# A change to a kernel

A Trainium2 kernel in raw Bass. Each change is traced through the code before it is run; then its result is given, and at the end why.

## The inputs

From the reference program:

~~~python
kernel_name = 'mk_conv_preact_d2_conv_nchw1024_r4_456f6f'
~~~

The reference program's inputs, by name, type and shape:

~~~text
x: float32 [16, 256, 32, 32]
L0_conv_W1: float32 [8, 16, 256]
L0_conv_b1: float32 [8, 16]
L0_conv_W2: float32 [8, 256, 16]
L0_conv_b2: float32 [8, 256]
L0_conv_Wg: float32 [8, 256]
L0_conv_bg: float32 [8]
L1_conv_in_proj_w: float32 [768, 256]
L1_conv_in_proj_b: float32 [768]
L1_conv_dw_w: float32 [256, 1, 3]
L1_conv_dw_b: float32 [256]
L1_conv_dbc_w: float32 [34, 256]
L1_conv_dbc_b: float32 [34]
L1_conv_A_log: float32 [2, 8]
L1_conv_Dparam: float32 [2]
L1_conv_mobius: float32 [2, 4]
L1_conv_out_proj_w: float32 [256, 256]
L1_conv_out_proj_b: float32 [256]
~~~

## The kernel

This version passes the check below. Parts that the changes do not touch are left out, as marked.

~~~python
import numpy as np
from contextlib import ExitStack
import concourse.bass as bass
from concourse import mybir
F32 = mybir.dt.float32
U32 = mybir.dt.uint32
ALU = mybir.AluOpType
ACT = mybir.ActivationFunctionType
AX = mybir.AxisListType
P = 128
B, C, IMG = 16, 256, 32
N = IMG * IMG
CT = C // P
H, S = 2, 8
E, R = 8, 16
NB = 2
PH = B // NB
NT = N // P
L = 16
CPT = P // L
NC = N // L
K1 = 1 + 2 * S
ROW = NB * (P + K1)
Q = NB * NT
HALF = 512
EPS = 1e-5
SEG, CUM, TOT = 0, Q * L, Q * L + Q
EEW = TOT + Q * CPT
# ... lines 29 to 36 left out
PRM_P, PRM_A, PRM_B, PRM_BIAS, PRM_W = 0, 2, 4, 6, 12
# ... lines 38 to 42 left out
    part = dict(
        ident=r == c, after=same & (r > c), upto=same & (r <= c), ones=np.ones((P, P)),
        group=((r // 8) == (c // 8)) / 8.0, before=c < r, notbefore=c >= r,
        fromstart=(r % L) <= c[:, :L], chunk=(r // L) == c[:, :CPT], causal=same & (c >= r),
        diag=(r % L) == c[:, :L],
        gridcol=np.concatenate([gx.reshape(NT, P).T, gy.reshape(NT, P).T], 1))
    table = np.concatenate([part[k].astype(np.float32) for k in CONST_WIDTHS], 1)
    return np.ascontiguousarray(table)
def build(nc, x_d, w1g_d, b1g_d, w2_d, b2_d, inw_d, inb_d, dww_d, dwb_d, dbcw_d, dbcb_d, alog_d,
          dpar_d, mob_d, outw_d, outb_d, const_d, out_d):
    with ExitStack() as ctx:
        def sb(name, width, dt=F32):
            return ctx.enter_context(nc.sbuf_tensor(name, [P, width], dt))
        def sem(name):
            return ctx.enter_context(nc.semaphore(name))
        def v(tensor, off, *dims, parts=P, p0=0):
            width = tensor.shape[1]
            assert off + sum(st_ * (n_ - 1) for st_, n_ in dims) < width if isinstance(off, int) else True, (tensor.name, off, dims)
            return bass.AP(tensor, p0 * width + off, [[width, parts]] + [list(d) for d in dims])
        xt_d = nc.dram_tensor("xt_scratch", [H * N, ROW], F32)
        yt_d = nc.dram_tensor("yt_scratch", [H * N, NB * P], F32)
        cd_d = nc.dram_tensor("cd_scratch", [H * N, S * NB], F32)
        cst = sb("cst", CONST_W)
        inw = sb("inw", CT * 3 * C)
        outw = sb("outw", CT * C)
        dbcw = sb("dbcw", CT * H * K1)
        small = sb("small", 96)
        xb = [sb("xb0", NB * CT * N), sb("xb1", NB * CT * N)]
        wsc = sb("wsc", NB * CT * 2 * C)
        xs = sb("xs", CT * (N + 2))
        xf = sb("xf", CT * N)
        stage = sb("stage", NT * H * ROW)
        xp = sb("xp", H * NT * ROW)
        crow = sb("crow", H * NT * L * S * NB)
        big = sb("big", S * EEW + S * Q * L)
# ... lines 78 to 86 left out
        ch = sb("ch", 4 * 2 * P)
        gt = sb("gt", NB * CT * N)
        rs = sb("rs", NB * CT * N)
        prm = sb("prm", B * PRM_W)
        pcur = sb("pcur", 2 * NB * PRM_W)
        idx = sb("idx", H * NT, U32)
        W_OFF = S * EEW
        INB, DWW, DWB, OUTB, DBCB, ANEG, DPAR, MOB = 0, 6, 12, 14, 16, 50, 66, 68
        pj = [ctx.enter_context(nc.psum_tensor(f"pj{i}", [P, HALF], F32)) for i in range(4)]
        tp = [ctx.enter_context(nc.psum_tensor(f"tp{i}", [P, HALF], F32)) for i in range(2)]
        sg = ctx.enter_context(nc.psum_tensor("sg", [P, HALF], F32))
        st = ctx.enter_context(nc.psum_tensor("st", [P, HALF], F32))
        def const(name, *dims, off=0, parts=P):
            width = CONST_WIDTHS[name]
            return v(cst, CONST_AT[name] + off, *(dims or ((1, width),)), parts=parts)
        weights_in = sem("weights_in")
        x_in = [[sem(f"x_in{par}{b}") for b in range(NB)] for par in range(2)]
        out_stored = [[sem(f"out_stored{par}{b}") for b in range(NB)] for par in range(2)]
        rows_scattered = sem("rows_scattered")
        rows_in = sem("rows_in")
        c_stored = sem("c_stored")
        crow_in = sem("crow_in")
        y_stored = sem("y_stored")
        y_gathered = sem("y_gathered")
        stats_done = sem("stats_done")
        stats_done_a = sem("stats_done_a")
        setup_v = sem("setup_v")
        setup_a = sem("setup_a")
        setup_p = sem("setup_p")
        setup_g = sem("setup_g")
# ... lines 117 to 130 stand in the diff
        sp_a = sem("sp_a")
        r_ready = sem("r_ready")
        sg_full = sem("sg_full")
# ... lines 134 to 137 left out
        m_step = sem("m_step")
        mblk_ready = sem("mblk_ready")
        st_full = sem("st_full")
# ... lines 141 to 154 stand in the diff
            eng.wait_ge(semaphore, value)
        def first(i):
            return isinstance(i, int) and i == 0
        def last_phase(i):
            return isinstance(i, int) and i == PH - 1
# ... lines 160 to 165 left out
        def x_view(par, b, ct, off=0, n=N):
            return v(xb[par], (b * CT + ct) * N + off, (1, n))
        x_dram = x_d.rearrange("b (t p) n -> p b t n", p=P)
        out_dram = out_d.rearrange("b (t p) n -> p b t n", p=P)
        block = ctx.enter_context(nc.Block())
        @block.sync
        def _(sp):
# ... lines 173 to 195 left out
            sp.dma_start(v(xp, 272, (1, 136), parts=1), b1g_d).then_inc(weights_in, 16)
            sp.dma_start(v(xp, 408, (1, C)), w2_d).then_inc(weights_in, 16)
            sp.dma_start(v(xp, 664, (1, C), parts=E), b2_d).then_inc(weights_in, 16)
            for i in range(2, PH + 2):
                sp.wait_ge(stats_done, i - 1)
                sp.wait_ge(stats_done_a, i - 1)
                for b in range(NB):
                    load_x(i % PH, i % 2, b)
            def load_rows(i):
                sp.wait_ge(rows_scattered, 256 * (i + 1))
                if first(i):
                    sp.wait_ge(params_ready, 1)
                else:
# ... lines 209 to 222 stand in the diff
                    sp.dma_start(bass.AP(yt_d, h * N * NB * P, [[NB * P, P], [P * NB * P, NT], [1, NB * P]]),
# ... lines 224 to 239 stand in the diff
                cycle(t * 2 + 2, 0, t + 1, True)
            for i in range(PH - 3, PH):
                cycle(i, i % 2, i // 2, i < PH - 2)
            for par in range(2):
                for b in range(NB):
                    sp.wait_ge(out_stored[par][b], 16 * (PH // 2))
        @block.gpsimd
        def _(pool):
            pool.wait_ge(params_ready, 1)
            def hold(semaphore, value):
                if isinstance(value, int) and value <= 0:
# ... lines 251 to 275 stand in the diff
                        k = h * NT + nt
# ... lines 277 to 294 stand in the diff
                        last = nc.gpsimd.tensor_tensor(
                            v(big, W_OFF + (s * Q + b * NT) * L, (L, NT), (1, L)),
# ... lines 297 to 323 stand in the diff
            def did(ins):
                ins.then_inc(setup_a, 1)
            act.wait_ge(weights_in, 16 * 16)
            did(nc.scalar.activation(v(small, ANEG, (1, 16)), v(small, ANEG, (1, 16)), ACT.Exp))
# ... lines 328 to 330 left out
            for k in range(4):
                last = nc.scalar.copy(v(crow, k * HALF, (1, HALF)), pj[k][:, :])
            did(last)
            for i in range(PH):
                act.wait_ge(x_in[i % 2][1], 16 * (i // 2 + 1))
# ... lines 336 to 339 left out
                nc.scalar.activation(v(gt, N, (1, N)), src, ACT.Square, accum_out=v(rs, 408 + i, (1, 1))).then_inc(stats_done_a, 1)
# ... lines 341 to 343 left out
            did(nc.scalar.activation(v(bc8, 0, (1, E), parts=B), v(bc8, 0, (1, E), parts=B), ACT.Exp,
                                     bias=v(bc8, 140, (1, 1), parts=B), accum_out=v(bc8, 141, (1, 1), parts=B)))
            act.wait_ge(setup_p, P_EXPERT)
            did(nc.scalar.activation(v(dts, 96, (1, 32)), v(tp[1], 0, (1, 32)), ACT.Exp, scale=-1.0))
            act.wait_ge(setup_v, V_VAR2)
            did(nc.scalar.activation(v(dts, 0, (1, 32)), v(dts, 0, (1, 32)), ACT.Sqrt))
# ... lines 350 to 365 stand in the diff
                    nc.scalar.activation(v(xf, ot * N, (1, N)), v(xf, ot * N, (1, N)), ACT.Silu,
                                         bias=v(small, DWB + ot, (1, 1))).then_inc(xf_ready, 1)
            def softplus(i):
# ... lines 369 to 372 left out
            def decays(i, h):
                act.wait_ge(sg_full, i * H + h + 1)
                if h == 0:
                    wait(act, y_full, i * Y_U)
                else:
                    act.wait_ge(w_ready, i * H + h)
                    act.wait_ge(hs_ready, (i * H + h) * NB * S)
                for s in range(S):
# ... lines 381 to 417 stand in the diff
                        act.wait_ge(o_full, i * O_U + k + 1)
                        nc.scalar.activation(v(rs, (b * CT + ot) * N + nt * HALF, (1, HALF)), pj[k % 4][:, :], ACT.Silu,
                                             bias=v(small, OUTB + ot, (1, 1))).then_inc(o_drained, 1)
# ... lines 421 to 444 stand in the diff
            n = [0]
            def link(ins):
                n[0] += 1
# ... lines 448 to 510 left out
                nc.vector.scalar_tensor_tensor(v(mblk, 2 * (N - P), (1, P)), span(lo, hi), mine, const("before"), ALU.is_le, ALU.mult, accum_out=count(2))
# ... lines 512 to 527 left out
            U = CT * B
            MEAN, SQ, T = 1024, 1024 + U, 1024 + 2 * U
# ... lines 530 to 598 left out
            nc.vector.tensor_copy(per_image(PRM_B), v(dts, 192, (B, CT), (1, B)))
            dve.wait_ge(setup_p, 6)
            link(nc.vector.tensor_tensor(v(prm, PRM_BIAS, (1, 6), (PRM_W, B)), v(tp[1], 0, (B, 6), (1, B)),
                                         v(small, INB, (1, 6), (0, B)), ALU.add))
            nc.vector.memset(v(m16, 0, (1, 1)), 0.0).then_inc(params_ready, 1)
# ... lines 604 to 610 stand in the diff
            def convolve(i, b):
                for ot in range(CT):
                    step = (i * NB + b) * CT * 3 + ot * 3
                    dve.wait_ge(a_drained, i * A_U + b * 4 + ot * 2 + 2)
                    wait(dve, x_full, (i * NB + b) * NT)
                    dst = v(xf, ot * N, (1, N))
                    tap = lambda k: v(xs, ot * (N + 2) + k, (1, N))
                    wt = lambda k: v(small, DWW + ot * 3 + k, (1, 1))
                    nc.vector.tensor_scalar(dst, tap(0), wt(0), None, ALU.mult).then_inc(conv_step, 1)
# ... lines 620 to 635 stand in the diff
            def part(h, off):
                return h * NT * ROW + NB * P + off
            def softplus(i):
# ... lines 639 to 641 left out
                wait(dve, sg_full, i * H)
                for h in range(H):
                    raw = v(xp, part(h, 0), (1, NB), (ROW, NT))
                    last = nc.vector.scalar_tensor_tensor(v(dts, AXO + h * Q, (NT, NB), (1, NT)), raw, -1.0, raw, ALU.mult, ALU.max)
                last.then_inc(sp_v, 1)
# ... lines 647 to 703 left out
            def token_weights(i, h):
# ... lines 705 to 707 left out
                nc.vector.tensor_tensor(W, W, v(bc8, DB, (1, S), (S, Q), (0, L)), ALU.mult).then_inc(m_step, 1)
                dve.wait_ge(m_step, ih * 3 + 1)
                nc.vector.tensor_reduce(m16[:, :], v(big, W_OFF, (1, Q * L), (Q * L, S)), AX.X, ALU.add).then_inc(m_step, 1)
                dve.wait_ge(m_step, ih * 3 + 2)
                nc.vector.scalar_tensor_tensor(v(m16, 0, (L, Q), (1, L)), const("diag", (0, Q), (1, L)),
                                               v(small, DPAR + h, (1, 1)), v(m16, 0, (L, Q), (1, L)),
                                               ALU.mult, ALU.add).then_inc(m_step, 1)
                dve.wait_ge(m_step, ih * 3 + 3)
# ... lines 716 to 740 stand in the diff
                    dve.wait_ge(o_drained, i * O_U + b * 4 + ot * 2 + 2)
                    nc.vector.tensor_tensor(x_view(par, b, ot), x_view(par, b, ot), v(rs, (b * CT + ot) * N, (1, N)),
                                            ALU.add).then_inc(out_ready, 1)
            def cycle(i, par, half):
                more = not last_phase(i)
# ... lines 746 to 777 stand in the diff
            U = CT * B
            MEAN, T = 1024, 1024 + 2 * U
            pe.wait_ge(weights_in, 16 * 16)
            pe.wait_ge(setup_v, V_DIAG)
            for k in range(4):
                last = nc.tensor.matmul(pj[k][:, :], const("ones"), v(big, k * HALF, (1, HALF)), start=True, stop=True)
            last.then_inc(setup_g, 1)
            pe.wait_ge(setup_v, V_STATS)
            nc.tensor.matmul(v(tp[0], 0, (1, 2 * U)), const("group"), v(rs, MEAN, (1, 2 * U)), start=True, stop=True).then_inc(setup_p, 1)
# ... lines 787 to 804 left out
            for ot in range(6):
                for ct in range(CT):
                    last = nc.tensor.matmul(v(tp[1], ot * B, (1, B)), v(inw, ct * 3 * C + ot * P, (1, P)),
# ... lines 808 to 810 left out
            def pj_slot(k, own, own_base, before):
                if k < 4:
                    if before:
                        wait(pe, before[0], before[1] - 3 + k)
                else:
                    pe.wait_ge(own, own_base + k - 3)
                return pj[k % 4]
            def tp_slot(k, own, own_base, before):
                if k < 2:
                    if before:
                        wait(pe, before[0], before[1] - 1 + k)
# ... lines 822 to 836 stand in the diff
                    o = tp_slot(nt, x_drained, i * X_U + b * NT, before)
                    tile = lambda ct: v(xf, ct * N + nt * P, (1, P))
                    for ct in range(CT):
                        nc.tensor.transpose(v(o, ct * P, (1, P)), tile(ct), const("ident"))
                    for ct in range(CT):
                        last = nc.tensor.matmul(v(o, 2 * P, (1, H * K1)), tile(ct), v(dbcw, ct * H * K1, (1, H * K1)),
                                                start=(ct == 0), stop=(ct == CT - 1))
                    last.then_inc(x_full, 1)
            def segments(i, h):
                wait(pe, ee_ready, i * H + h)
                nc.tensor.matmul(v(sg, SEG, (1, Q * L)), const("after"), v(rseg, h * Q * L, (1, Q * L)), start=True, stop=True)
# ... lines 848 to 852 left out
            def chunk_sums(i, h, b):
                wait(pe, hs_ready, ((i * H + h) * NB + b) * S)
                pe.wait_ge(blk_ready, (i * H + h) * 2 + 1)
                for g in range(NT):
                    last = nc.tensor.matmul(v(st, g * CPT * S, (1, CPT * S)), x_rows(h, b, g),
                                            v(bblk, (b * NT + g) * CPT * S, (1, CPT * S)), start=True, stop=True)
                last.then_inc(st_full, 1)
            def turn(i, h, k, before):
                b, gp = divmod(k, 4)
                o = tp_slot(k, t_drained, i * T_U + h * 8, before)
                if gp == 0:
                    pe.wait_ge(blk_ready, (i * H + h) * 2 + 2)
                    pe.wait_ge(hs_ready, ((i * H + h) * NB + b + 1) * S)
                nc.tensor.transpose(v(o, 0, (1, P)), v(cblk, (b * NT + 2 * gp) * CPT * S, (1, P)), const("ident"))
                nc.tensor.transpose(v(o, P, (1, P)), v(hs, (b * (NC + 1) + 2 * gp * CPT) * S, (1, P)), const("ident")).then_inc(t_full, 1)
            def result(i, h, k, before):
                b, gp = divmod(k, 4)
                u = h * 8 + k
                if gp == 0:
                    pj_slot(2 * b + 1, None, None, before)
                    pe.wait_ge(mblk_ready, i * H + h + 1)
                pe.wait_ge(t_drained, i * T_U + u + 1)
                for e in range(2):
                    g = 2 * gp + e
                    d = v(pj[2 * b + e], gp * P, (1, P))
                    nc.tensor.matmul(d, v(mblk, (b * NT + g) * P, (1, P)), x_rows(h, b, g), start=True, stop=False)
                    half_rows = dict(parts=64, p0=64 * e)
                    last = nc.tensor.matmul(d, v(ch, (u % CH) * 2 * P, (1, P), **half_rows),
# ... lines 881 to 906 stand in the diff
                    last.then_inc(y_full, 1)
            def output(i, before):
# ... lines 909 to 915 stand in the diff
                                                v(gt, (b * CT + h) * N + nt * HALF, (1, HALF)), start=(h == 0), stop=(h == CT - 1))
# ... lines 917 to 951 stand in the diff
V_STATS = 63
V_VAR1 = 67
# ... lines 954 to 979 left out
        inw=by_tile(w[L1 + "in_proj_w"].T),
# ... lines 981 to 1001 left out
~~~

## The check

Each version is built for the chip and then run in the instruction-level simulator with its race detector on. The run must end, and the outputs must be finite and agree with the reference within bounds. A version can fail by a data race, a semaphore race, a deadlock, NaN or inf, wrong values, a read of memory that it has not written, or a refusal by the build. The simulator fills memory that was never written with NaN and refuses most reads of bytes that still belong to an earlier tile.

## Change 1, to the kernel above

~~~diff
--- before.py
+++ after.py
@@ -117,14 +117,17 @@
         params_ready = sem("params_ready")
         pcur_ready = sem("pcur_ready")
         wa_ready = sem("wa_ready")
-        wc_ready = sem("wc_ready")
+        wg_ready = sem("wg_ready")
+        wr_ready = sem("wr_ready")
         a_full, a_drained = sem("a_full"), sem("a_drained")
         g_full, g_drained = sem("g_full"), sem("g_drained")
+        e_full, e_drained = sem("e_full"), sem("e_drained")
         o_full, o_drained = sem("o_full"), sem("o_drained")
         r_drained = sem("r_drained")
         x_full, x_drained = sem("x_full"), sem("x_drained")
         t_full, t_drained = sem("t_full"), sem("t_drained")
         y_full, y_drained = sem("y_full"), sem("y_drained")
+        stage_ready = sem("stage_ready")
         conv_step = sem("conv_step")
         xf_ready = sem("xf_ready")
         sp_v = sem("sp_v")
@@ -141,14 +144,14 @@
         hs_ready = sem("hs_ready")
         ch_used = sem("ch_used")
         g_ready = sem("g_ready")
-        z_half = sem("z_half")
         z_ready = sem("z_ready")
         x1_ready = sem("x1_ready")
         out_ready = sem("out_ready")
         pool_passed = sem("pool_passed")
-        A_U, R_U, G_U, O_U = NB * 4, H * NB * 2, NB * 8, NB * 4
+        A_U, R_U, G_U, E_U, O_U = NB * 4, H * NB * 2, NB * 4, NB * 4, NB * 4
         X_U, T_U, Y_U = NB * NT, H * NB * NT // 2, NB * H * 2
         CH = 4
+        AHEAD = 2
         def wait(eng, semaphore, value):
             if isinstance(value, int) and value <= 0:
                 return
@@ -209,14 +212,22 @@
                     sp.wait_ge(ch_used, T_U * i)
                 sp.dma_start(v(xp, 0, (ROW, H * NT), (1, ROW)),
                              bass.AP(xt_d, 0, [[ROW, P], [P * ROW, H * NT], [1, ROW]])).then_inc(rows_in, 16)
+            def store_c(i):
                 sp.wait_ge(rows_in, 16 * (i + 1))
                 sp.dma_start(bass.AP(cd_d, 0, [[S * NB, P], [P * S * NB, H * NT], [1, S * NB]]),
                              v(xp, NB * (P + 1 + S), (ROW, H * NT), (1, S * NB))).then_inc(c_stored, 16)
+            def load_c(i):
                 sp.wait_ge(c_stored, 16 * (i + 1))
-                for c in range(CPT):
-                    run = L * S * NB
-                    sp.dma_start(v(crow, 0, (run, H * NT), (1, run), parts=L, p0=c * L),
-                                 bass.AP(cd_d, c * run, [[0, L], [CPT * run, H * NT], [1, run]])).then_inc(crow_in, 16)
+                run = L * S * NB
+                for h in range(H):
+                    for c in range(CPT):
+                        sp.dma_start(v(crow, h * NT * run, (run, NT), (1, run), parts=L, p0=c * L),
+                                     bass.AP(cd_d, (h * NT * CPT + c) * run, [[0, L], [CPT * run, NT], [1, run]])).then_inc(crow_in, 16)
+            def store_out(i, par, b):
+                sp.wait_ge(out_ready, (i * NB + b + 1) * CT)
+                at = i * NB + b
+                dst = out_dram[:, at:at + 1] if isinstance(at, int) else out_dram[:, bass.ds(at, 1)]
+                sp.dma_start(dst, v(xb[par], b * CT * N, (CT * N, 1), (N, CT), (1, N))).then_inc(out_stored[par][b], 16)
             def cycle(i, par, half, more):
                 for h in range(H):
                     sp.wait_ge(r_drained, i * R_U + (h + 1) * 4)
@@ -224,16 +235,19 @@
                                  v(rs, h * NT * NB * P, (NB * P, NT), (1, NB * P))).then_inc(y_stored, 16)
                 if not last_phase(i):
                     load_rows(i + 1)
-                for b in range(NB):
-                    sp.wait_ge(out_ready, (i * NB + b + 1) * CT)
-                    at = i * NB + b
-                    dst = out_dram[:, at:at + 1] if isinstance(at, int) else out_dram[:, bass.ds(at, 1)]
-                    sp.dma_start(dst, v(xb[par], b * CT * N, (CT * N, 1), (N, CT), (1, N))).then_inc(out_stored[par][b], 16)
+                store_out(i, par, 0)
+                if not last_phase(i):
+                    store_c(i + 1)
+                store_out(i, par, 1)
+                if not last_phase(i):
+                    load_c(i + 1)
                 if more:
                     for b in range(NB):
                         sp.wait_ge(out_stored[par][b], 16 * (half + 1))
                         load_x(i + 2, par, b)
             load_rows(0)
+            store_c(0)
+            load_c(0)
             cycle(0, 0, 0, True)
             with sp.Fori(0, (PH - 4) // 2) as t:
                 cycle(t * 2 + 1, 1, t, True)
@@ -251,25 +265,26 @@
                     return
                 pool.wait_ge(semaphore, value)
                 pool.sem_inc(pool_passed, 1)
-            def scaled(i, par, b, col, n, ready):
+            def scaled(par, b, slot, col, ready):
                 for ct in range(CT):
-                    last = nc.gpsimd.tensor_scalar(v(wsc, (b * CT + ct) * 2 * C, (1, n)), v(inw, ct * 3 * C + col, (1, n)),
+                    last = nc.gpsimd.tensor_scalar(v(wsc, (b * CT + ct) * 2 * C + slot * C, (1, C)), v(inw, ct * 3 * C + col, (1, C)),
                                                    v(pcur, (par * NB + b) * PRM_W + PRM_P + ct, (1, 1)), 0.0,
                                                    ALU.mult, ALU.add)
                 last.then_inc(ready, 1)
-            def weights_a(i, par):
-                hold(pcur_ready, i + 1)
+            def weights_x(i, par, b):
                 if not first(i):
-                    hold(g_full, G_U * (i - 1))
+                    hold(g_full, (i - 1) * G_U + (b + 1) * 4)
+                scaled(par, b, 0, 0, wa_ready)
+            def weights_gate(i, par, b):
+                hold(a_full, i * A_U + (b + 1) * 4)
+                scaled(par, b, 0, 2 * C, wg_ready)
+            def weights_residual(i, par):
+                hold(e_full, i * E_U)
                 for b in range(NB):
-                    scaled(i, par, b, 0, C, wa_ready)
-            def weights_g(i, par):
-                hold(a_full, A_U * (PH if last_phase(i) else i + 2))
-                for b in range(NB):
-                    scaled(i, par, b, C, 2 * C, wc_ready)
-            def scatter(i):
-                for nt in range(NT):
-                    hold(x_drained, i * X_U + NT + nt + 1)
+                    scaled(par, b, 1, C, wr_ready)
+            def scatter(i, tiles):
+                for nt in tiles:
+                    hold(stage_ready, i * NT + nt + 1)
                     if nt == 0:
                         hold(rows_in, 16 * i)
                     for h in range(H):
@@ -277,18 +292,19 @@
                         pool.indirect_dma_start(
                             out=xt_d.ap(), out_offset=bass.IndirectOffsetOnAxis(ap=idx[:, k:k + 1], axis=0),
                             in_=v(stage, (nt * H + h) * ROW, (1, ROW)), in_offset=None).then_inc(rows_scattered, 16)
-            def gather(i):
-                hold(y_stored, 32 * (i + 1))
-                hold(mblk_ready, H * (i + 1))
-                hold(hs_ready, H * NB * S * (i + 1))
-                for h in range(H):
-                    for nt in range(NT):
-                        k = h * NT + nt
-                        pool.indirect_dma_start(
-                            out=v(big, k * NB * P, (1, NB * P)), out_offset=None, in_=yt_d.ap(),
-                            in_offset=bass.IndirectOffsetOnAxis(ap=idx[:, k:k + 1], axis=0)).then_inc(y_gathered, 16)
+            def gather(i, h):
+                hold(y_stored, 32 * i + 16 * (h + 1))
+                if h == 0:
+                    hold(mblk_ready, H * (i + 1))
+                    hold(hs_ready, H * NB * S * (i + 1))
+                for nt in range(NT):
+                    k = h * NT + nt
+                    pool.indirect_dma_start(
+                        out=v(big, k * NB * P, (1, NB * P)), out_offset=None, in_=yt_d.ap(),
+                        in_offset=bass.IndirectOffsetOnAxis(ap=idx[:, k:k + 1], axis=0)).then_inc(y_gathered, 16)
             def weigh(i, h):
                 hold(ee_ready, i * H + h + 1)
+                hold(crow_in, 16 * CPT * (i * H + h + 1))
                 hold(m_step, (i * H + h) * 3)
                 for s in range(S):
                     for b in range(NB):
@@ -297,27 +313,42 @@
                             v(big, s * EEW + SEG + b * NT * L, (L, NT), (1, L)),
                             v(crow, h * NT * L * S * NB + s * NB + b, (L * S * NB, NT), (S * NB, L)), ALU.mult)
                 last.then_inc(w_ready, 1)
-            def residual(i, par):
-                for b in range(NB):
-                    hold(g_full, i * G_U + (b + 1) * 8)
-                    for ct in range(CT):
-                        o = (par * NB + b) * PRM_W
-                        last = nc.gpsimd.tensor_scalar(x_view(par, b, ct), x_view(par, b, ct), v(pcur, o + PRM_A + ct, (1, 1)),
-                                                       v(pcur, o + PRM_B + ct, (1, 1)), ALU.mult, ALU.add)
-                    last.then_inc(x1_ready, 1)
+            def residual(i, par, b):
+                hold(e_full, i * E_U + 6 + 2 * b)
+                for ct in range(CT):
+                    o = (par * NB + b) * PRM_W
+                    last = nc.gpsimd.tensor_scalar(x_view(par, b, ct), x_view(par, b, ct), v(pcur, o + PRM_A + ct, (1, 1)),
+                                                   v(pcur, o + PRM_B + ct, (1, 1)), ALU.mult, ALU.add)
+                last.then_inc(x1_ready, 1)
             def cycle(i, par, half):
-                if not last_phase(i):
-                    weights_a(i + 1, 1 - par)
-                hold(crow_in, 16 * CPT * (i + 1))
+                more = not last_phase(i)
+                if more:
+                    hold(pcur_ready, i + 2)
+                    weights_x(i + 1, 1 - par, 0)
                 weigh(i, 0)
+                if more:
+                    weights_x(i + 1, 1 - par, 1)
+                weights_residual(i, par)
                 weigh(i, 1)
-                weights_g(i, par)
-                if not last_phase(i):
-                    scatter(i + 1)
-                gather(i)
-                residual(i, par)
-            weights_a(0, 0)
-            scatter(0)
+                if more:
+                    weights_gate(i + 1, 1 - par, 0)
+                    weights_gate(i + 1, 1 - par, 1)
+                gather(i, 0)
+                if more:
+                    scatter(i + 1, range(0, 2))
+                gather(i, 1)
+                if more:
+                    scatter(i + 1, range(2, 6))
+                residual(i, par, 0)
+                if more:
+                    scatter(i + 1, range(6, NT))
+                residual(i, par, 1)
+            hold(pcur_ready, 1)
+            for b in range(NB):
+                weights_x(0, 0, b)
+            for b in range(NB):
+                weights_gate(0, 0, b)
+            scatter(0, range(NT))
             phases(pool, cycle)
         @block.scalar
         def _(act):
@@ -350,16 +381,15 @@
             act.wait_ge(params_ready, 1)
             def bias(par, b, ot):
                 return v(pcur, (par * NB + b) * PRM_W + PRM_BIAS + ot, (1, 1))
-            def project(i, par, b):
+            def project(i, par, b, ot):
                 act.wait_ge(pcur_ready, i + 1)
-                for ot in range(CT):
-                    if b or not first(i):
-                        act.wait_ge(conv_step, (i * NB + b - 1) * CT * 3 + (ot + 1) * 3)
-                    for nt in range(2):
-                        k = b * 4 + ot * 2 + nt
-                        act.wait_ge(a_full, i * A_U + k + 1)
-                        nc.scalar.activation(v(xs, ot * (N + 2) + 1 + nt * HALF, (1, HALF)), pj[k % 4][:, :], ACT.Silu,
-                                             bias=bias(par, b, ot)).then_inc(a_drained, 1)
+                if b or not first(i):
+                    act.wait_ge(conv_step, (i * NB + b - 1) * CT * 3 + (ot + 1) * 3)
+                for nt in range(2):
+                    k = b * 4 + ot * 2 + nt
+                    act.wait_ge(a_full, i * A_U + k + 1)
+                    nc.scalar.activation(v(xs, ot * (N + 2) + 1 + nt * HALF, (1, HALF)), pj[k % 4][:, :], ACT.Silu,
+                                         bias=bias(par, b, ot)).then_inc(a_drained, 1)
             def convolved(i, b):
                 for ot in range(CT):
                     act.wait_ge(conv_step, (i * NB + b) * CT * 3 + (ot + 1) * 3)
@@ -381,37 +411,57 @@
                     last = nc.scalar.activation(v(big, s * EEW, (1, EEW)), v(sg, 0, (1, EEW)), ACT.Exp,
                                                 scale=v(small, ANEG + h * S + s, (1, 1)))
                 last.then_inc(ee_ready, 1)
+            def rows_out(i, b):
+                if b == 0:
+                    wait(act, rows_scattered, 256 * i)
+                for nt in range(NT):
+                    act.wait_ge(x_full, i * X_U + b * NT + nt + 1)
+                    o = nt * H * ROW
+                    nc.scalar.copy(v(stage, o + b * P, (ROW, H), (1, P)), v(tp[nt % 2], 0, (P, H), (1, P)))
+                    nc.scalar.copy(v(stage, o + NB * P + b, (ROW, H), (NB, K1)),
+                                   v(tp[nt % 2], 2 * P, (K1, H), (1, K1))).then_inc(x_drained, 1)
+            def turned(i, h, ks):
+                for k in ks:
+                    u = h * 8 + k
+                    act.wait_ge(t_full, i * T_U + u + 1)
+                    wait(act, ch_used, i * T_U + u + 1 - CH)
+                    nc.scalar.copy(v(ch, (u % CH) * 2 * P, (1, 2 * P)), v(tp[u % 2], 0, (1, 2 * P))).then_inc(t_drained, 1)
+            def result(i, h, b):
+                if h == 0 and b == 0:
+                    wait(act, out_ready, i * NB * CT)
+                act.wait_ge(ch_used, i * T_U + (h * NB + b) * 4 + 4)
+                for e in range(2):
+                    k = (h * NB + b) * 2 + e
+                    nc.scalar.copy(v(rs, (h * NT + e) * NB * P + b * P, (2 * NB * P, 4), (1, P)),
+                                   v(pj[k % 4], 0, (P, 4), (1, P))).then_inc(r_drained, 1)
             def results(i, h):
-                if h == 0:
-                    wait(act, out_ready, i * NB * CT)
+                turned(i, h, range(0, 4 + AHEAD))
+                result(i, h, 0)
+                turned(i, h, range(4 + AHEAD, 8))
+                result(i, h, 1)
+            def gate(i, par, units):
+                for k in units:
+                    b, ct, nt = k // 4, k // 2 % 2, k % 2
+                    if k == 0:
+                        wait(act, o_full, i * O_U)
+                    act.wait_ge(g_full, i * G_U + k + 1)
+                    nc.scalar.activation(v(gt, (b * CT + ct) * N + nt * HALF, (1, HALF)), pj[k % 4][:, :], ACT.Silu,
+                                         bias=bias(par, b, 4 + ct)).then_inc(g_drained, 1)
+            def gate_again(i):
                 for b in range(NB):
-                    act.wait_ge(ch_used, i * T_U + (h * NB + b) * 4 + 4)
-                    for e in range(2):
-                        k = (h * NB + b) * 2 + e
-                        nc.scalar.copy(v(rs, (h * NT + e) * NB * P + b * P, (2 * NB * P, 4), (1, P)),
-                                       v(pj[k % 4], 0, (P, 4), (1, P))).then_inc(r_drained, 1)
-            def gate_and_residual(i, par, b):
-                if b == 0:
-                    wait(act, o_full, i * O_U)
-                for ct in range(CT):
-                    for nt in range(2):
-                        k = b * 8 + ct * 2 + nt
-                        act.wait_ge(g_full, i * G_U + k + 1)
-                        nc.scalar.activation(v(gt, (b * CT + ct) * N + nt * HALF, (1, HALF)), pj[k % 4][:, :], ACT.Silu,
-                                             bias=bias(par, b, 4 + ct)).then_inc(g_drained, 1)
-                    act.wait_ge(g_drained, i * G_U + b * 8 + ct * 2 + 2)
-                    g = v(gt, (b * CT + ct) * N, (1, N))
-                    nc.scalar.activation(g, g, ACT.Silu).then_inc(g_ready, 1)
-                if b == 0:
-                    act.wait_ge(y_stored, 32 * (i + 1))
-                for ct in range(CT):
-                    for nt in range(2):
-                        k = b * 8 + 4 + ct * 2 + nt
-                        act.wait_ge(g_full, i * G_U + k + 1)
-                        nc.scalar.activation(v(rs, (b * CT + ct) * N + nt * HALF, (1, HALF)), pj[k % 4][:, :], ACT.Silu,
-                                             bias=bias(par, b, 2 + ct)).then_inc(g_drained, 1)
+                    for ct in range(CT):
+                        act.wait_ge(g_drained, i * G_U + b * 4 + ct * 2 + 2)
+                        g = v(gt, (b * CT + ct) * N, (1, N))
+                        nc.scalar.activation(g, g, ACT.Silu).then_inc(g_ready, 1)
+            def residual(i, par):
+                act.wait_ge(y_stored, 32 * (i + 1))
+                for k in range(E_U):
+                    ct, b, nt = k // 4, k // 2 % 2, k % 2
+                    act.wait_ge(e_full, i * E_U + k + 1)
+                    nc.scalar.activation(v(rs, (b * CT + ct) * N + nt * HALF, (1, HALF)), pj[k % 4][:, :], ACT.Silu,
+                                         bias=bias(par, b, 2 + ct)).then_inc(e_drained, 1)
             def output(i, b):
-                act.wait_ge(z_ready, (i * NB + b + 1) * 4)
+                act.wait_ge(z_ready, i * 4 + 3 + b)
                 for ot in range(CT):
                     for nt in range(2):
                         k = b * 4 + ot * 2 + nt
@@ -421,24 +471,33 @@
             def cycle(i, par, half):
                 more = not last_phase(i)
                 softplus(i)
-                if more:
-                    project(i + 1, 1 - par, 0)
+                gate(i, par, range(0, 2))
                 decays(i, 0)
+                gate(i, par, range(2, 8))
+                if more:
+                    project(i + 1, 1 - par, 0, 0)
+                decays(i, 1)
+                if more:
+                    project(i + 1, 1 - par, 0, 1)
+                results(i, 0)
                 if more:
                     convolved(i + 1, 0)
-                    project(i + 1, 1 - par, 1)
-                decays(i, 1)
-                results(i, 0)
+                    for ot in range(CT):
+                        project(i + 1, 1 - par, 1, ot)
+                    rows_out(i + 1, 0)
+                gate_again(i)
+                results(i, 1)
                 if more:
                     convolved(i + 1, 1)
-                results(i, 1)
-                for b in range(NB):
-                    gate_and_residual(i, par, b)
+                    rows_out(i + 1, 1)
+                residual(i, par)
                 for b in range(NB):
                     output(i, b)
             for b in range(NB):
-                project(0, 0, b)
+                for ot in range(CT):
+                    project(0, 0, b, ot)
                 convolved(0, b)
+                rows_out(0, b)
             phases(act, cycle)
         @block.vector
         def _(dve):
@@ -604,7 +663,7 @@
             def take_params(i, par):
                 if not (isinstance(i, int) and i < 2):
                     dve.wait_ge(x1_ready, (i - 1) * NB)
-                    dve.wait_ge(g_drained, (i - 1) * G_U)
+                    dve.wait_ge(e_drained, (i - 1) * E_U)
                 src = (v(prm, i * NB * PRM_W, (1, NB * PRM_W)) if isinstance(i, int)
                        else prm[:, bass.ds(i * (NB * PRM_W), NB * PRM_W)])
                 nc.vector.tensor_copy(v(pcur, par * NB * PRM_W, (1, NB * PRM_W)), src).then_inc(pcur_ready, 1)
@@ -620,16 +679,11 @@
                     for k in (1, 2):
                         dve.wait_ge(conv_step, step + k)
                         nc.vector.scalar_tensor_tensor(dst, tap(k), wt(k), dst, ALU.mult, ALU.add).then_inc(conv_step, 1)
-            def rows_out(i, b):
-                if b == 0:
-                    wait(dve, rows_scattered, 256 * i)
+            def add_bias(i):
                 for nt in range(NT):
-                    k = b * NT + nt
-                    dve.wait_ge(x_full, i * X_U + k + 1)
-                    o = nt * H * ROW
-                    nc.vector.tensor_copy(v(stage, o + b * P, (ROW, H), (1, P)), v(tp[k % 2], 0, (P, H), (1, P)))
-                    nc.vector.tensor_tensor(v(stage, o + NB * P + b, (ROW, H), (NB, K1)), v(tp[k % 2], 2 * P, (K1, H), (1, K1)),
-                                            v(small, DBCB, (K1, H), (1, K1)), ALU.add).then_inc(x_drained, 1)
+                    dve.wait_ge(x_drained, i * X_U + NT + nt + 1)
+                    d = v(stage, nt * H * ROW + NB * P, (ROW, H), (NB, K1), (1, NB))
+                    nc.vector.tensor_tensor(d, d, v(small, DBCB, (K1, H), (1, K1), (0, NB)), ALU.add).then_inc(stage_ready, 1)
             HQ = H * Q
             AXO, UO, WO, LO, MO, DO = 0, 32, 64, 96, 128, 192
             DB, DBE, CS = 0, Q * S, 2 * Q * S
@@ -716,25 +770,20 @@
                 wait(dve, ch_used, ih * 8)
                 nc.vector.tensor_tensor(v(mblk, 0, (P, Q), (L, CPT), (1, L)), v(m16, 0, (L, Q), (0, CPT), (1, L)),
                                         const("causal", (0, Q), (L, CPT), (1, L)), ALU.mult).then_inc(mblk_ready, 1)
-            def turned(i, h):
-                for k in range(8):
-                    u = h * 8 + k
-                    dve.wait_ge(t_full, i * T_U + u + 1)
-                    wait(dve, ch_used, i * T_U + u + 1 - CH)
-                    nc.vector.tensor_copy(v(ch, (u % CH) * 2 * P, (1, 2 * P)), v(tp[u % 2], 0, (1, 2 * P))).then_inc(t_drained, 1)
-            def gated(i, b):
-                for h in range(H):
+            def gated(i, h):
+                for b in range(NB):
                     dve.wait_ge(g_ready, (i * NB + b) * CT + h + 1)
+                    o = (b * CT + h) * N
                     for nq in range(2):
-                        k = (b * H + h) * 2 + nq
+                        k = (h * NB + b) * 2 + nq
                         dve.wait_ge(y_full, i * Y_U + k + 1)
-                        o = (b * CT + h) * N + nq * HALF
-                        nc.vector.tensor_tensor(v(gt, o, (1, HALF)), v(tp[k % 2], 0, (1, HALF)), v(gt, o, (1, HALF)),
-                                                ALU.mult).then_inc(y_drained, 1)
-                        dve.wait_ge(y_drained, i * Y_U + k + 1)
-                        dve.wait_ge(g_drained, i * G_U + b * 8 + 4 + h * 2 + nq + 1)
-                        nc.vector.tensor_tensor(v(gt, o, (1, HALF)), v(gt, o, (1, HALF)), v(rs, o, (1, HALF)),
-                                                ALU.add).then_inc(z_ready, 1)
+                        half_gate = v(gt, o + nq * HALF, (1, HALF))
+                        nc.vector.tensor_tensor(half_gate, v(tp[k % 2], 0, (1, HALF)), half_gate, ALU.mult).then_inc(y_drained, 1)
+                for b in range(NB):
+                    o = (b * CT + h) * N
+                    dve.wait_ge(y_drained, i * Y_U + h * 4 + b * 2 + 2)
+                    dve.wait_ge(e_drained, i * E_U + h * 4 + b * 2 + 2)
+                    nc.vector.tensor_tensor(v(gt, o, (1, N)), v(gt, o, (1, N)), v(rs, o, (1, N)), ALU.add).then_inc(z_ready, 1)
             def output(i, par, b):
                 dve.wait_ge(x1_ready, i * NB + b + 1)
                 for ot in range(CT):
@@ -746,32 +795,27 @@
                 if more:
                     take_params(i + 1, 1 - par)
                 softplus(i)
-                if more:
-                    convolve(i + 1, 0)
                 factors(i, 0)
                 scans(i, 0, 0)
                 scans(i, 0, 1)
                 token_weights(i, 0)
                 if more:
-                    rows_out(i + 1, 0)
-                turned(i, 0)
-                if more:
-                    convolve(i + 1, 1)
+                    convolve(i + 1, 0)
                 factors(i, 1)
                 scans(i, 1, 0)
                 scans(i, 1, 1)
                 token_weights(i, 1)
                 if more:
-                    rows_out(i + 1, 1)
-                turned(i, 1)
-                gated(i, 0)
-                gated(i, 1)
-                output(i, par, 0)
-                output(i, par, 1)
+                    convolve(i + 1, 1)
+                    add_bias(i + 1)
+                for h in range(H):
+                    gated(i, h)
+                for b in range(NB):
+                    output(i, par, b)
             take_params(0, 0)
             for b in range(NB):
                 convolve(0, b)
-                rows_out(0, b)
+            add_bias(0)
             phases(dve, cycle)
         @block.tensor
         def _(pe):
@@ -822,15 +866,18 @@
                 else:
                     pe.wait_ge(own, own_base + k - 1)
                 return tp[k % 2]
-            def project(i, par, half, b, before):
-                pe.wait_ge(x_in[par][b], 16 * (PH // 2 + half + 1))
-                pe.wait_ge(wa_ready, i * NB + b + 1)
-                for k in range(4):
+            def part(o, par, b, slot, ot, nt):
+                for ct in range(CT):
+                    last = nc.tensor.matmul(o[:, :], v(wsc, (b * CT + ct) * 2 * C + slot * C + ot * P, (1, P)),
+                                            x_view(par, b, ct, nt * HALF, HALF), start=(ct == 0), stop=(ct == CT - 1))
+                return last
+            def project(i, par, half, b, before, units=range(4)):
+                for k in units:
+                    if k == 0:
+                        pe.wait_ge(x_in[par][b], 16 * (PH // 2 + half + 1))
+                        pe.wait_ge(wa_ready, i * NB + b + 1)
                     o = pj_slot(k, a_drained, i * A_U + b * 4, before)
-                    for ct in range(CT):
-                        last = nc.tensor.matmul(o[:, :], v(wsc, (b * CT + ct) * 2 * C + (k // 2) * P, (1, P)),
-                                                x_view(par, b, ct, (k % 2) * HALF, HALF), start=(ct == 0), stop=(ct == CT - 1))
-                    last.then_inc(a_full, 1)
+                    part(o, par, b, 0, k // 2, k % 2).then_inc(a_full, 1)
             def rows(i, b, before):
                 pe.wait_ge(xf_ready, (i * NB + b + 1) * CT)
                 for nt in range(NT):
@@ -881,26 +928,28 @@
                                             v(ch, (u % CH) * 2 * P + P, (1, P), **half_rows), start=False, stop=True)
                 last.then_inc(ch_used, 1)
             def results(i, h, before_t, before_r):
-                ahead = 2
-                for k in range(ahead):
+                for k in range(AHEAD):
                     turn(i, h, k, before_t)
                 for k in range(8):
-                    if k + ahead < 8:
-                        turn(i, h, k + ahead, before_t)
+                    if k + AHEAD < 8:
+                        turn(i, h, k + AHEAD, before_t)
                     result(i, h, k, before_r)
-            def gate_and_residual(i, par, b, before):
-                pe.wait_ge(wc_ready, i * NB + b + 1)
-                for k in range(8):
-                    ot = (k // 2 + 2) % 4
-                    o = pj_slot(k if b == 0 else k + 8, g_drained, i * G_U, before)
-                    for ct in range(CT):
-                        last = nc.tensor.matmul(o[:, :], v(wsc, (b * CT + ct) * 2 * C + ot * P, (1, P)),
-                                                x_view(par, b, ct, (k % 2) * HALF, HALF), start=(ct == 0), stop=(ct == CT - 1))
-                    last.then_inc(g_full, 1)
-            def turn_back(i, before):
-                pe.wait_ge(y_gathered, 256 * (i + 1))
-                for k in range(Y_U):
-                    b, h, nq = k // 4, k // 2 % 2, k % 2
+            def gate(i, par, units, before):
+                for k in units:
+                    b = k // 4
+                    if k % 4 == 0:
+                        pe.wait_ge(wg_ready, i * NB + b + 1)
+                    o = pj_slot(k, g_drained, i * G_U, before)
+                    part(o, par, b, 0, k // 2 % 2, k % 2).then_inc(g_full, 1)
+            def residual(i, par, before):
+                pe.wait_ge(wr_ready, (i + 1) * NB)
+                for k in range(E_U):
+                    o = pj_slot(k, e_drained, i * E_U, before)
+                    part(o, par, k // 2 % 2, 1, k // 4, k % 2).then_inc(e_full, 1)
+            def turn_back(i, h, before):
+                pe.wait_ge(y_gathered, 256 * i + 128 * (h + 1))
+                for k in range(h * 4, h * 4 + 4):
+                    b, nq = k // 2 % 2, k % 2
                     o = tp_slot(k, y_drained, i * Y_U, before)
                     for e in range(4):
                         last = nc.tensor.transpose(v(o, e * P, (1, P)), v(big, (h * NT + nq * 4 + e) * NB * P + b * P, (1, P)), const("ident"))
@@ -909,7 +958,7 @@
                 for k in range(O_U):
                     b, ot, nt = k // 4, k // 2 % 2, k % 2
                     if k % 4 == 0:
-                        pe.wait_ge(z_ready, (i * NB + b + 1) * 4)
+                        pe.wait_ge(z_ready, i * 4 + 3 + b)
                     o = pj_slot(k, o_drained, i * O_U, before)
                     for h in range(CT):
                         last = nc.tensor.matmul(o[:, :], v(outw, h * C + ot * P, (1, P)),
@@ -917,35 +966,45 @@
                     last.then_inc(o_full, 1)
             def cycle(i, par, half):
                 more = not last_phase(i)
-                next_half = half + par
-                before_a = (a_drained, A_U) if first(i) else (o_drained, i * O_U)
-                a_all = (a_drained, (i + 2) * A_U)
-                before_x = (x_drained, X_U) if first(i) else (y_drained, i * Y_U)
-                if more:
-                    project(i + 1, 1 - par, next_half, 0, before_a)
+                nxt = (i + 1, 1 - par, half + par)
+                before_g = (a_drained, A_U) if first(i) else (o_drained, i * O_U)
+                before_t = (x_drained, X_U) if first(i) else (y_drained, i * Y_U)
+                g_all = (g_drained, (i + 1) * G_U)
+                gate(i, par, range(0, 2), before_g)
                 pe.wait_ge(r_ready, i * 2 + 2)
                 segments(i, 0)
-                if more:
-                    project(i + 1, 1 - par, next_half, 1, (a_drained, (i + 1) * A_U + 4))
+                gate(i, par, range(2, 5), before_g)
                 chunk_sums(i, 0, 0)
                 segments(i, 1)
+                gate(i, par, range(5, 7), before_g)
                 chunk_sums(i, 0, 1)
-                if more:
-                    rows(i + 1, 0, before_x)
-                results(i, 0, (x_drained, (i + 1) * X_U + NT) if more else (y_drained, i * Y_U),
-                        a_all if more else (o_drained, i * O_U))
+                gate(i, par, range(7, 8), before_g)
+                if more:
+                    project(*nxt, 0, g_all)
+                results(i, 0, before_t, (a_drained, (i + 1) * A_U + 4) if more else g_all)
+                r_half = (r_drained, i * R_U + 4)
+                if more:
+                    project(*nxt, 1, r_half, range(0, 2))
                 chunk_sums(i, 1, 0)
+                if more:
+                    project(*nxt, 1, r_half, range(2, 4))
                 chunk_sums(i, 1, 1)
-                if more:
-                    rows(i + 1, 1, (t_drained, i * T_U + 8))
-                results(i, 1, (x_drained, (i + 2) * X_U) if more else (t_drained, i * T_U + 8), (r_drained, i * R_U + 4))
-                gate_and_residual(i, par, 0, (r_drained, (i + 1) * R_U))
-                gate_and_residual(i, par, 1, None)
-                turn_back(i, (t_drained, (i + 1) * T_U))
-                output(i, (g_drained, (i + 1) * G_U))
+                t_half = (t_drained, i * T_U + 8)
+                if more:
+                    rows(i + 1, 0, t_half)
+                results(i, 1, (x_drained, (i + 1) * X_U + NT) if more else t_half,
+                        (a_drained, (i + 2) * A_U) if more else r_half)
+                t_all = (t_drained, (i + 1) * T_U)
+                if more:
+                    rows(i + 1, 1, t_all)
+                before_y = (x_drained, (i + 2) * X_U) if more else t_all
+                turn_back(i, 0, before_y)
+                residual(i, par, (r_drained, (i + 1) * R_U))
+                turn_back(i, 1, None)
+                output(i, (e_drained, (i + 1) * E_U))
             project(0, 0, 0, 0, None)
+            rows(0, 0, None)
             project(0, 0, 0, 1, (a_drained, 4))
-            rows(0, 0, None)
             rows(0, 1, (x_drained, NT))
             phases(pe, cycle)
 V_MOB = 6
~~~

### Trace

1. The hunks, in order.
- Semaphores: `wc_ready` becomes `wg_ready` and `wr_ready`. `e_full`, `e_drained` and `stage_ready` are added, `z_half` goes, and `G_U` drops from 16 to 8 with `E_U` = 8.
- SP: `store_c`, `load_c` and `store_out` are split out. The crow load becomes 16 DMAs, 8 per `h`, on `crow_in`.
- Pool: the weight scaling is split over wsc slots 0 and 1. `scatter` takes tile ranges, `gather` goes per `h`, `weigh` holds `crow_in`, and `residual` goes per `b`.
- ACT: `project` goes per `ot`. `rows_out` and `turned` move here from DVE. `gate`, `gate_again` and `residual` replace the joint function.
- DVE: `add_bias` on stage, `gated` per `h`, and one full-width add per (h, b).
- PE: `gate`, `residual` and `turn_back(h)`, with a new bank order over pj and tp.

2. wsc slot 0 holds the x weights, then the gate weights. Can one overwrite the other early? `weights_gate(i,par,b)` holds `a_full` at i*8+(b+1)*4, after the x projections of that b. `weights_x(i+1,..,b)` holds `g_full` at i*8+(b+1)*4, after that b's four gate units. Slot 1 holds `e_full` at i*8, the end of the previous residual. Slot 0 and slot 1 are both ordered.

3. PE banks pj. In cycle 1, gate units 0..3 wait `o_drained` 8-3+k, and units 4..7 wait `g_drained` 8+k-3. `project(*nxt,0)` waits on `g_all`. `results(1,0)` calls `pj_slot(2b+1)` with `a_drained` 20, so it waits for 18 for banks 0 and 1 and for 20 for banks 2 and 3. `project(*nxt,1)` waits `r_drained` 9..12 unit by unit, matching four drains per h. `results(1,1)` waits `a_drained` 22 and 24, the residual units wait `r_drained`, and output waits `e_drained`. In the last cycle the `else` arms name `g_all` and `r_half`. The pj banks close.

4. tp banks. `results(i,0)` waits on `y_drained` (or `x_drained` 16 at first), `rows(i+1,0)` on `t_drained` i*16+8, `results(i,1)` on `x_drained` (i+1)*16+8, `rows(i+1,1)` on `t_all`, and `turn_back(i,0)` on `before_y`. `turn_back(i,1,None)` has k = 4..7, which takes the `own` arm with `y_drained`. These close.

5. Is there a deadlock between ACT and PE over the turns? PE issues turn 0,1, then turn 2, result 0, up to turn 5, result 3. ACT drains 0..5 first; k = 5 needs `ch_used` only 2. `result(i,h,0)` then needs 4, which result 3 supplies after turn 5. ACT `turned(6,8)` follows, and PE's turn 7 needs drain 5. No cycle.

6. Is there a cycle around DVE `add_bias(i+1)` before `gated`? It needs `x_drained` from `rows_out(i+1,1)`, hence `rows(i+1,1)` on PE, which precedes `turn_back` and needs `t_all`, `xf_ready` and, from its third unit on, `x_drained` of its own earlier units. `convolve(i+1,1)` needs `x_full` (i+1)*16+8 from `rows(i+1,0)`, earlier on PE. DVE multiplies all four y halves of an h before the adds that wait `e_drained`, so PE gets past `turn_back(i,0)` to `residual`. No cycle.

7. `gated` counts: k = (h*2+b)*2+nq on DVE equals the PE order h*4+b*2+nq. `e_drained` h*4+b*2+2 matches ACT's ct, b, nt order. `z_ready` i*4+3+b is the h=1 add of that b, after its h=0 add. Pool `residual` at `e_full` 6 has b=0 units 0,1,4,5 done; at 8, b=1. These agree.

8. `add_bias`: three free dimensions of H, K1, NB, both inputs SBUF, two b columns each. ACT wrote both b columns before `x_drained` 16+nt+1 of that phase, and the scatter reads after `stage_ready`. Legal and ordered.

9. The crow load. `load_c` runs `for h in range(H): for c in range(CPT):` with `.then_inc(crow_in, 16)` on every DMA: eight DMAs for h=0 and eight for h=1, with no wait between them. Pool now runs `hold(crow_in, 16 * CPT * (i * H + h + 1))`. At i=0, h=0 the value is 128; at h=1 it is 256. At 128, which DMAs have counted? All 16 may be in flight, 256 increments in all. Nothing requires the first 128 to be those of h=0. The Trainium skill's DMA page states that DMAs in flight sharing a semaphore can let a wait pass before the earlier one has landed, and that completion is not FIFO per issuing engine. `weigh(0,0)` reads crow for h=0 straight after the hold. The old code had eight DMAs per phase and waited for all 128, so only the full count was used. This wait can be met by h=1's increments.

10. Does another wait cover it? `weigh(i,h)` also holds `ee_ready` and `m_step`, which come from ACT and DVE work and do not depend on the crow loads of that h. On SP, nothing after `load_c(0)` gates its own DMAs. Not closed.

11. The same form elsewhere. `y_stored`: SP issues the h=0 store at `r_drained` i*8+4 and the h=1 store at i*8+8, with no wait on the first. Pool `hold(y_stored, 32 * i + 16 * (h + 1))` at h=0 can count part of the h=1 store if that is issued first; by then usually the first has landed, but nothing orders it. `y_gathered`: PE waits 256*i+128 while `gather(i,1)` adds eight more DMAs to the same semaphore with no wait on the first eight. Both were full-count waits before.

12. The remaining full counts hold: `rows_scattered` 256*(i+1) still waits for all 16 scatters of a phase, and `out_stored` and `x_in` are separate per par and b.

13. Weighing: engine ordering, banks and indices close. The `crow_in` wait at 128 comes first, in phase 0, and is structural on every schedule: sixteen concurrent DMAs on one semaphore with a wait at half. It shows as a semaphore race, with stale crow data as its possible consequence. The pass case would need the detector to treat one queue's DMAs as ordered. The forecast is a semaphore race.

Verdict before the run: it fails with a semaphore race (chance of passing: 13 in 100).

### Result

The version failed with a semaphore race.

~~~text
SemaphoreRace: Pool (I-501) waits for semaphore $112 crow_in >= 128, which can be met by SP (I-110) (incremented it to 16), SP (I-111) (incremented it to 32), SP (I-112) (incremented it to 48), SP (I-113) (incremented it to 64), SP (I-114) (incremented it to 80), SP (I-115) (incremented it to 96), SP (I-116) (incremented it to 112), SP (I-117) (incremented it to 128) and also by SP (I-118) (incremented it to 144), SP (I-119) (incremented it to 160), SP (I-120) (incremented it to 176), SP (I-121) (incremented it to 192), SP (I-122) (incremented it to 208), SP (I-123) (incremented it to 224), SP (I-124) (incremented it to 240), SP (I-125) (incremented it to 256): on hardware the wait may pass after either.
~~~

## Trying a fix

Steps 9 and 11 already found this fault. `crow_in >= 128`, the hold in `weigh(0, 0)`, can be met by the h=1 loads SP I-118 to I-125 as well as by the h=0 loads I-110 to I-117. The second half of the DMAs needs a wait on the first; `y_stored` and `y_gathered` need the same.

~~~diff
--- before.py
+++ after.py
@@ -221,4 +221,6 @@
                 run = L * S * NB
                 for h in range(H):
+                    if h:
+                        sp.wait_ge(crow_in, 16 * CPT * (i * H + h))
                     for c in range(CPT):
                         sp.dma_start(v(crow, h * NT * run, (run, NT), (1, run), parts=L, p0=c * L),
@@ -232,4 +234,6 @@
                 for h in range(H):
                     sp.wait_ge(r_drained, i * R_U + (h + 1) * 4)
+                    if h:
+                        sp.wait_ge(y_stored, 32 * i + 16 * h)
                     sp.dma_start(bass.AP(yt_d, h * N * NB * P, [[NB * P, P], [P * NB * P, NT], [1, NB * P]]),
                                  v(rs, h * NT * NB * P, (NB * P, NT), (1, NB * P))).then_inc(y_stored, 16)
@@ -295,4 +299,6 @@
             def gather(i, h):
                 hold(y_stored, 32 * i + 16 * (h + 1))
+                if h:
+                    hold(y_gathered, 256 * i + 128 * h)
                 if h == 0:
                     hold(mblk_ready, H * (i + 1))
~~~

Each second half is now issued only after its issuer has seen the first half's full count, so its increments come after every increment that the half-count wait needs. The new waits name only DMAs already issued, so they close no cycle. The totals are unchanged. What remains is a second fault behind the first: `gather(i, 0)` names all of `yt_d` while the h=1 store may write its other half, and the new orders on `big`, `pj` and `tp` have not run to the end. Chance of passing: 69 in 100.

The patched version passed the check.

The pass confirms that the three waits together close the race and that no second fault appears in this check; it was not run on a chip. The `crow_in` wait cures the reported fault. The `y_stored` and `y_gathered` waits were not tested alone. The per-`h` split stays, but the overlap of the two halves' DMAs goes, and SP and Pool stand at the new waits. The forecast's doubt over `yt_d` did not come true.

## Why change 1 failed

An increment that a wait did not count is safe when it is ordered after that wait, or after the increments that the wait counted. The second eight loads had neither order. The message, and the Trainium skill's DMA page on DMAs in flight that share a semaphore, bear out that such a wait can pass early. Before the change there were eight DMAs a phase, and the wait was for all of them. A chip would be exposed too: `weigh(0, 0)` could read crow rows of h=0 that have not landed (not run on a chip).

The trace in hindsight. The forecast before the run was right, and step 9 decided it. Step 11 holds for the missing order, but its condition "if that is issued first" is wrong: SP always issues the h=0 store first, and the wait can still count increments of the h=1 store because that store is issued without a wait for the h=0 store to land. `gather(i, 0)` and `gather(i, 1)` are separated on Pool by `hold(y_stored, ...)`, but that does not wait for the first gathers. The patched version mends `y_stored` and `y_gathered` as well; whether those two would have been reported alone was not run. Step 8 has a wrong number: `add_bias` waits for `i * X_U + NT + nt + 1`, which is 8+nt+1 within the phase, not 16+nt+1; its conclusion holds.

To carry over. When a batch of DMAs on one semaphore is split so that a consumer waits for part of the count, check that the later DMAs are issued only after the earlier part has landed or after that wait has passed, or that each part has its own semaphore.
